# Earlier hand-over steps in the pipelined attention batches: digit counts, output turning and projection, and max-splitting across the Tensor, Scalar and Vector engines

A Trainium2 kernel in raw Bass, reviewed for correctness before it was run.

## The reference

~~~python
import numpy as np
import jax
import jax.numpy as jnp
def _softmax(x, axis=-1):
    return jax.nn.softmax(x, axis=axis)
def _gelu(x):
    return jax.nn.gelu(x, approximate=True)
def _silu(x):
    return jax.nn.silu(x)
def _sigmoid(x):
    return jax.nn.sigmoid(x)
def _layernorm(x, axis=-1, eps=1e-05):
    m = jnp.mean(x, axis=axis, keepdims=True)
    v = jnp.var(x, axis=axis, keepdims=True)
    return (x - m) / jnp.sqrt(v + eps)
def _scatter_add(tgt, idx, src, axis=0):
    return tgt.at[idx].add(src)
def _segment_sum(src, seg, n):
    return jax.ops.segment_sum(src, seg, n)
kernel_name = 'mk_recurrent_d2_jaxref_r8_ea4c8f'
def setup_inputs(seed: int=0):
    np.random.seed(seed)
    _w = jnp.asarray
    def _L0_attn_setup():
        import jax, jax.numpy as jnp
        import numpy as np
        B, S, D_IN, D, H = (2, 256, 128, 128, 16)
        HD = D // H
        key = jax.random.key(seed)
        k1, k2, k3 = jax.random.split(key, 3)
        lim_qkv = float(np.sqrt(6.0 / (D_IN + 3 * D)))
        lim_o = float(np.sqrt(6.0 / (D + D)))
        return {'x': jax.random.normal(k1, (B, S, D_IN), dtype=jnp.float32), 'w_qkv': jax.random.uniform(k2, (3 * D, D_IN), dtype=jnp.float32, minval=-lim_qkv, maxval=lim_qkv), 'b_qkv': jnp.zeros((3 * D,), dtype=jnp.float32), 'w_o': jax.random.uniform(k3, (D, D), dtype=jnp.float32, minval=-lim_o, maxval=lim_o), 'b_o': jnp.zeros((D,), dtype=jnp.float32)}
    _L0_attn_in = _L0_attn_setup()
    def _L0_ffn_setup():
        import jax, jax.numpy as jnp
        import numpy as np
        LN_EPS = 1e-05
        def layer_norm(x, g, b):
            mu = jnp.mean(x, axis=-1, keepdims=True)
            var = jnp.var(x, axis=-1, keepdims=True)
            return (x - mu) / jnp.sqrt(var + LN_EPS) * g + b
        def balanced_assignment(scores):
            T, E = scores.shape
            C = T // E
            taken = jnp.zeros((T,), dtype=bool)
            parts = []
            for e in range(E):
                s = jnp.where(taken, -jnp.inf, scores[:, e])
                _, idx = jax.lax.top_k(s, C)
                parts.append(idx)
                taken = taken.at[idx].set(True)
            return jnp.concatenate(parts)
        key = jax.random.key(seed)
        ks = jax.random.split(key, 4)
        B, S, D, F, E = (4, 256, 128, 512, 8)
        return {'x': jax.random.normal(ks[0], (B, S, D), dtype=jnp.float32), 'centroids': jax.random.normal(ks[1], (E, D), dtype=jnp.float32) * 0.1, 'ln_g': jnp.ones((D,), dtype=jnp.float32), 'ln_b': jnp.zeros((D,), dtype=jnp.float32), 'w1': jax.random.normal(ks[2], (E, D, F), dtype=jnp.float32) * 0.02, 'b1': jnp.zeros((E, F), dtype=jnp.float32), 'w2': jax.random.normal(ks[3], (E, F, D), dtype=jnp.float32) * 0.02, 'b2': jnp.zeros((E, D), dtype=jnp.float32)}
    _L0_ffn_in = _L0_ffn_setup()
    def _L1_attn_setup():
        import jax, jax.numpy as jnp
        import numpy as np
        HEADS = 16
        key = jax.random.key(seed)
        k1, k2, k3, k4 = jax.random.split(key, 4)
        C, T, E = (8, 512, 128)
        D = E // HEADS
        x = jax.random.normal(k1, (C, T, E), dtype=jnp.float32)
        Wq = jax.random.normal(k2, (D, D), dtype=jnp.float32) * (1.0 / np.sqrt(D))
        Wk = jax.random.normal(k3, (D, D), dtype=jnp.float32) * (1.0 / np.sqrt(D))
        Wv = jax.random.normal(k4, (D, D), dtype=jnp.float32) * (1.0 / np.sqrt(D))
        return {'x': x, 'Wq': Wq, 'Wk': Wk, 'Wv': Wv}
    _L1_attn_in = _L1_attn_setup()
    def _L1_ffn_setup():
        import jax, jax.numpy as jnp
        import numpy as np
        E = 8
        D = 128
        H = 256
        TOP_K = 2
        key = jax.random.key(seed)
        k_x, k_g, k_w1, k_w2 = jax.random.split(key, 4)
        B, S = (4, 256)
        inp = {'input': jax.random.normal(k_x, (B, S, D), dtype=jnp.float32), 'Wg': jax.random.normal(k_g, (D, E), dtype=jnp.float32) * 0.02, 'W1': jax.random.normal(k_w1, (E, D, H), dtype=jnp.float32) * 0.02, 'b1': jnp.zeros((E, H), dtype=jnp.float32), 'W2': jax.random.normal(k_w2, (E, H, D), dtype=jnp.float32) * 0.02, 'b2': jnp.zeros((E, D), dtype=jnp.float32)}
        return inp
    _L1_ffn_in = _L1_ffn_setup()
    _d = {'L0_attn_x': _L0_attn_in['x'], 'L0_attn_w_qkv': _L0_attn_in['w_qkv'], 'L0_attn_b_qkv': _L0_attn_in['b_qkv'], 'L0_attn_w_o': _L0_attn_in['w_o'], 'L0_attn_b_o': _L0_attn_in['b_o'], 'L0_ffn_centroids': _L0_ffn_in['centroids'], 'L0_ffn_ln_g': _L0_ffn_in['ln_g'], 'L0_ffn_ln_b': _L0_ffn_in['ln_b'], 'L0_ffn_w1': _L0_ffn_in['w1'], 'L0_ffn_b1': _L0_ffn_in['b1'], 'L0_ffn_w2': _L0_ffn_in['w2'], 'L0_ffn_b2': _L0_ffn_in['b2'], 'L1_attn_Wq': _L1_attn_in['Wq'], 'L1_attn_Wk': _L1_attn_in['Wk'], 'L1_attn_Wv': _L1_attn_in['Wv'], 'L1_ffn_Wg': _L1_ffn_in['Wg'], 'L1_ffn_W1': _L1_ffn_in['W1'], 'L1_ffn_b1': _L1_ffn_in['b1'], 'L1_ffn_W2': _L1_ffn_in['W2'], 'L1_ffn_b2': _L1_ffn_in['b2']}
    _x0 = _d['L0_attn_x']
    _d['L0_attn_x'] = jax.random.normal(jax.random.fold_in(jax.random.key(seed), 1), (16, 256, 128), dtype=_x0.dtype)
    del _x0
    return _d
def reference(L0_attn_x, L0_attn_w_qkv, L0_attn_b_qkv, L0_attn_w_o, L0_attn_b_o, L0_ffn_centroids, L0_ffn_ln_g, L0_ffn_ln_b, L0_ffn_w1, L0_ffn_b1, L0_ffn_w2, L0_ffn_b2, L1_attn_Wq, L1_attn_Wk, L1_attn_Wv, L1_ffn_Wg, L1_ffn_W1, L1_ffn_b1, L1_ffn_W2, L1_ffn_b2):
    def _L0_attn_ref(x, w_qkv, b_qkv, w_o, b_o):
        import jax, jax.numpy as jnp
        import numpy as np
        B, S, D_IN, D, H = (2, 256, 128, 128, 16)
        HD = D // H
        b, s, _ = x.shape
        qkv = jnp.einsum('bsd,ed->bse', x, w_qkv) + b_qkv
        qkv = qkv.reshape(b, s, H, 3 * HD).transpose(0, 2, 1, 3)
        q, k, v = jnp.split(qkv, 3, axis=-1)
        scale = 1.0 / jnp.sqrt(jnp.asarray(HD, dtype=q.dtype))
        logits = jnp.einsum('bhqd,bhkd->bhqk', q, k) * scale
        attn = jax.nn.softmax(logits, axis=-1)
        vals = jnp.einsum('bhqk,bhkd->bhqd', attn, v)
        vals = vals.transpose(0, 2, 1, 3).reshape(b, s, D)
        return jnp.einsum('bsd,ed->bse', vals, w_o) + b_o
    def _L0_ffn_ref(x, centroids, ln_g, ln_b, w1, b1, w2, b2):
        import jax, jax.numpy as jnp
        import numpy as np
        LN_EPS = 1e-05
        def layer_norm(x, g, b):
            mu = jnp.mean(x, axis=-1, keepdims=True)
            var = jnp.var(x, axis=-1, keepdims=True)
            return (x - mu) / jnp.sqrt(var + LN_EPS) * g + b
        def balanced_assignment(scores):
            T, E = scores.shape
            C = T // E
            taken = jnp.zeros((T,), dtype=bool)
            parts = []
            for e in range(E):
                s = jnp.where(taken, -jnp.inf, scores[:, e])
                _, idx = jax.lax.top_k(s, C)
                parts.append(idx)
                taken = taken.at[idx].set(True)
            return jnp.concatenate(parts)
        D = x.shape[-1]
        feat = x.reshape(-1, D)
        T = feat.shape[0]
        E = centroids.shape[0]
        C = T // E
        norm = layer_norm(feat, ln_g, ln_b)
        scores = jax.lax.stop_gradient(norm @ centroids.T)
        sort_by_expert = balanced_assignment(scores)
        routed = feat[sort_by_expert].reshape(E, C, D)
        h = layer_norm(routed, ln_g, ln_b)
        h = jax.nn.gelu(jnp.einsum('ecd,edf->ecf', h, w1) + b1[:, None, :])
        h = jnp.einsum('ecf,efd->ecd', h, w2) + b2[:, None, :]
        out = routed + h
        inv = jnp.zeros((T,), dtype=jnp.int32).at[sort_by_expert].set(jnp.arange(T, dtype=jnp.int32))
        return out.reshape(T, D)[inv].reshape(x.shape)
    def _L1_attn_ref(x, Wq, Wk, Wv):
        import jax, jax.numpy as jnp
        import numpy as np
        HEADS = 16
        C, T, E = x.shape
        H = HEADS
        D = E // H
        xr = x.reshape(C, T, H, D)
        q = jnp.einsum('cthd,ed->cthe', xr, Wq)
        k = jnp.einsum('cthd,ed->cthe', xr, Wk)
        v = jnp.einsum('cthd,ed->cthe', xr, Wv)
        diag_scores = jnp.einsum('cthd,cthd->cth', q, k) / jnp.sqrt(jnp.asarray(E, x.dtype))
        probs = jax.nn.softmax(diag_scores, axis=0)
        vsum = v.sum(axis=1)
        attn = probs[..., None] * vsum[:, None, :, :]
        return attn.reshape(C, T, E)
    def _L1_ffn_ref(input, Wg, W1, b1, W2, b2):
        import jax, jax.numpy as jnp
        import numpy as np
        E = 8
        D = 128
        H = 256
        TOP_K = 2
        logits = jnp.einsum('bsd,de->bse', input, Wg)
        probs = jax.nn.softmax(logits, axis=-1)
        top_vals, top_idx = jax.lax.top_k(probs, TOP_K)
        top_vals = top_vals / jnp.sum(top_vals, axis=-1, keepdims=True)
        onehot = jax.nn.one_hot(top_idx, E, dtype=input.dtype)
        mask = jnp.sum(onehot, axis=2)
        scores = jnp.sum(onehot * top_vals[..., None], axis=2)
        xm = input[None] * jnp.moveaxis(mask, -1, 0)[..., None]
        h = jnp.einsum('ebsd,edh->ebsh', xm, W1) + b1[:, None, None, :]
        h = jax.nn.relu(h)
        y = jnp.einsum('ebsh,ehd->ebsd', h, W2) + b2[:, None, None, :]
        out = jnp.sum(y * jnp.moveaxis(scores, -1, 0)[..., None], axis=0)
        return out
    x = L0_attn_x
    xn = _layernorm(x, axis=-1)
    s = _L0_attn_ref(xn, L0_attn_w_qkv, L0_attn_b_qkv, L0_attn_w_o, L0_attn_b_o)
    g = _silu(_L0_ffn_ref(xn, L0_ffn_centroids, L0_ffn_ln_g, L0_ffn_ln_b, L0_ffn_w1, L0_ffn_b1, L0_ffn_w2, L0_ffn_b2))
    x = x + s * g
    xn = _layernorm(x, axis=-1)
    s = _L1_attn_ref(xn, L1_attn_Wq, L1_attn_Wk, L1_attn_Wv)
    g = _silu(_L1_ffn_ref(xn, L1_ffn_Wg, L1_ffn_W1, L1_ffn_b1, L1_ffn_W2, L1_ffn_b2))
    x = x + s * g
    return x
_drawn_inputs = setup_inputs
def setup_inputs(seed=0):
    import zlib
    import numpy as np
    out = dict(_drawn_inputs(seed))
    spreads = {'L0_attn_b_qkv': (0.0, 0.1),
     'L0_attn_b_o': (0.0, 0.1),
     'L0_ffn_ln_g': (1.0, 0.6),
     'L0_ffn_ln_b': (0.0, 0.8),
     'L0_ffn_b1': (0.0, 0.8),
     'L0_ffn_b2': (0.0, 0.696),
     'L1_ffn_b1': (0.0, 0.79),
     'L1_ffn_b2': (0.0, 0.1)}
    factors = {'L0_ffn_centroids': 4.742,
     'L0_ffn_w1': 8.0,
     'L0_ffn_w2': 7.854,
     'L1_attn_Wq': 4.07,
     'L1_attn_Wk': 3.657,
     'L1_ffn_W1': 2.857}
    for name, (base, spread) in spreads.items():
        noise = np.random.default_rng([zlib.crc32(name.encode()), seed]).standard_normal(out[name].shape)
        drawn = base * np.exp(spread * noise) if base else spread * noise
        out[name] = jnp.asarray(drawn.astype(out[name].dtype))
    for name, factor in factors.items():
        out[name] = (out[name] * factor).astype(out[name].dtype)
    return out
~~~

## The kernel before

This version passed the check below.

Parts that the change does not touch are left out, as marked.

~~~python
from contextlib import ExitStack
import numpy as np
import concourse.bass as bass
from concourse import mybir
F32, BF16, F16 = mybir.dt.float32, mybir.dt.bfloat16, mybir.dt.float16
I32, U32, U16 = mybir.dt.int32, mybir.dt.uint32, mybir.dt.uint16
ALU, ACT, AX = mybir.AluOpType, mybir.ActivationFunctionType, mybir.AxisListType
P = 128
B, S, D = 16, 256, 128
H, HD = 16, 8
TOK = B * S
NT = TOK // P
GT = 4
GN = GT * P
NG = NT // GT
E0, F0 = 8, 512
CAP = TOK // E0
E1, H1 = 8, 256
EPS = 1e-5
REP = 16
ROUNDS = 4
HALF = 65536.0
STEPS = [float(REP ** (ROUNDS - 1 - r)) for r in range(ROUNDS)]
DONE = [sum(STEPS[:r]) for r in range(ROUNDS + 1)]
PIECES = (slice(0, 10), slice(10, H))
COUMINUS_TAT = ((3, 6, 9, 12), (1, 4, 7, 10))
SUM_AFTER = 3
RUNS = ((0, 3), (3, 2), (5, 1))
KROWS = 96
MROW = 96
PACK = {"c_ident": P, "c_sums": 4 * (HD + 1), "c_block": P, "c_thr": 2 * ROUNDS, "c_low": E1 * E1, "w_q": P, "w_k": P, "w_v": P, "w_o": P,
        "cent": E0, "b_qk": 2, "ln_gb": 2, "w_g": E1, "b1m": 2 * E1}
PACK_H = {"c_pick": REP, "c_nge": P, "c_neq": P, "c_tri": P}
STACK = 2
def host_constants():
    p = np.arange(P)
    j = (p % REP).astype(np.float64)
    cols = [(0.5 - j * STEPS[r] + DONE[r]) * unit for unit in (HALF, 1.0) for r in range(ROUNDS)]
    first = (p % REP == 0)[:, None]
    earlier = first & (p[:, None] // REP < p[None, :] // REP)
    sums = np.zeros((P, 4 * (HD + 1)))
    for n in range(4):
        sums[32 * n:32 * n + HD + 1, n * (HD + 1):(n + 1) * (HD + 1)] = np.eye(HD + 1)
    low = np.tril(np.ones((E1, E1)), -1)[None].repeat(P, 0)
    return {
        "c_ident": np.eye(P, dtype=np.float32),
        "c_sums": sums.astype(np.float32),
        "c_block": (p[:, None] // HD == p[None, :] // HD).astype(np.float32),
        "c_thr": np.stack(cols, 1).astype(np.float32),
        "c_pick": (p[:, None] % REP == np.arange(REP)[None]).astype(np.float16),
        "c_nge": (-1.0 * first * np.ones((1, P))).astype(np.float16),
        "c_neq": (1.0 * first - 1.0 * earlier).astype(np.float16),
        "c_tri": (p[:, None] < p[None, :]).astype(np.float16),
        "c_low": low.reshape(P, E1 * E1).astype(np.float32),
    }
class Chain:
    def __init__(self, engine, sem):
        self.engine, self.sem, self.base, self.n = engine, sem, 0, 0
    def link(self, ins):
        ins.then_inc(self.sem, 1)
        self.n += 1
        self.engine.wait_ge(self.sem, self.base + self.n)
    def mark(self, ins):
        ins.then_inc(self.sem, 1)
        self.n += 1
    def need(self):
        self.engine.wait_ge(self.sem, self.base + self.n)
    def loop(self, i, per):
        self.start, self.per, self.base = self.n, per, i * per
    def end(self, rounds):
        assert self.n - self.start == self.per, f"{self.n - self.start} links in a round"
        self.base, self.n = 0, self.start + self.per * rounds
def flat(ap):
    return ap.rearrange("p a n -> p (a n)")
def two_layers(nc, a, out):
    with ExitStack() as ctx:
        def sb(name, shape, dt=F32):
            return ctx.enter_context(nc.sbuf_tensor(name, shape, dt))
        def sem(name):
            return ctx.enter_context(nc.semaphore(name))
        bank = [ctx.enter_context(nc.psum_tensor(f"bank{i}", [P, 512], F32)) for i in range(8)]
        pack, pack_h = sb("pack", [P, sum(PACK.values())]), sb("pack_h", [P, sum(PACK_H.values())], F16)
        def packed(tile, widths, name):
            start = sum(list(widths.values())[:list(widths).index(name)])
            return tile[:, start:start + widths[name]]
        ident, pick_sums, block_mask, thr, low_f, w_q, w_k, w_v, w_o, cent, b_qk, ln_gb, w_g, b1m_f = (
            packed(pack, PACK, n) for n in PACK)
        pick, nge, neq, tri = (packed(pack_h, PACK_H, n) for n in PACK_H)
        low = low_f.rearrange("p (a b) -> p a b", a=E1)
        b1m = b1m_f.rearrange("p (e t) -> p e t", e=E1)
        ident_b, ident_h = sb("ident_b", [P, P], BF16), sb("ident_h", [P, P], F16)
        ones_h, ones_f = sb("ones_h", [P, GN], F16), sb("ones_f", [P, P])
        b_v, b_o = sb("b_v", [P, P]), sb("b_o", [P, P])
# ... lines 94 to 98 left out
        STACKS_END = STACK * 2 * H * S // 2
# ... lines 100 to 126 left out
        T, L, BASE, DIG, QUOTA, MINUS_T = (st[:, i:i + 1] for i in range(6))
# ... lines 128 to 132 left out
        def dram(name, shape, dt=F32):
            return nc.dram_tensor(name, shape, dt).ap()
# ... lines 135 to 208 left out
        W_ALL = 16 * len(first_loads)
        PIECE_LOAD = 16 * 2 * len(RUNS)
        PARTS_STORE = 16 * 3 * 2
        QW = 4 * (HD + 1)
        ROUNDS_A = NG // 2
        PAIRS = (B - 2) // 2
        TX, TZ = (0, 6), (1, 7)
        LT, MX, PV, CNT, TR = (2, 3), (0, 1, 7), 4, 5, 6
        MX_OF = [MX[u % 3] for u in range(15)] + [MX[1]]
        MX_LAG = [min(k for k in range(1, 17) if MX_OF[u - k] == MX_OF[u]) for u in range(16)]
        UNITS = [range(2 + -(-h * 14 // 11), min(16, 2 + -(-(h + 1) * 14 // 11))) if h < 11 else () for h in range(H)]
        E_LOADS = 16 * 5
        EARLY = UNITS[0].stop
        SEARCH_LINKS = 30
        KEY_STORES = 2 * 2
        ENOUGH = float(2 * CAP - TOK)
# ... lines 225 to 370 left out
        def _(act):
            for dst, src in first_loads:
                nc.scalar.dma_start(dst, src).then_inc(w_in, 16)
            act.wait_ge(var_ok, 1)
            nc.scalar.activation(roots, roots, ACT.Sqrt).then_inc(root_ok, 1)
            act.wait_ge(w_in, W_ALL)
            act.sem_inc(sc_evac, 1)
            def turned(g, par):
                act.wait_ge(tr_done, g + 1)
                nc.scalar.activation(xT[:, par], bank[TX[par]][:, :], ACT.Copy)
                nc.scalar.activation(zT[:, par], bank[TZ[par]][:, :], ACT.Identity, bias=ln_gb[:, 1:2],
                                     scale=ln_gb[:, 0:1]).then_inc(t_evac, 1)
            def projected(g, par, more, stored_before):
                act.wait_ge(proj_done, g + 1)
                act.wait_ge(split_done, g + 1)
                if stored_before is not None:
                    act.wait_ge(parts_out[par], stored_before)
                for w in range(2):
                    nc.scalar.activation(qkf[:, par, w], bank[2 + w][:, :], ACT.Identity, bias=b_qk[:, w:w + 1])
                for w in range(2):
                    ins = nc.scalar.activation(parts[:, par, 0, w], bank[2 + w][:, :], ACT.Identity,
                                               bias=b_qk[:, w:w + 1])
                ins.then_inc(qk_evac, 1)
                nc.scalar.activation(sT[:, bass.ds(g * GN, GN)], bank[5][0:E0, :], ACT.Copy).then_inc(sc_evac, 1)
                if more:
                    turned(g + 2, par)
                act.wait_ge(rest1, g + 1)
                nc.scalar.activation(parts[:, par, 1], qkf[:, par], ACT.Copy).then_inc(part2, 1)
            for par in range(2):
                turned(par, par)
            for par in range(2):
                projected(par, par, True, None)
            with act.Fori(1, ROUNDS_A - 1) as i:
                for par in range(2):
                    projected(i * 2 + par, par, True, i * PARTS_STORE)
            for par in range(2):
                projected(NG - 2 + par, par, False, (ROUNDS_A - 1) * PARTS_STORE)
            act.sem_inc(lt_free, 2)
            act.sem_inc(pv_free, 1)
            def keep_o(m, par, quad):
                act.wait_ge(pv_done, m + 9)
                if quad == 0:
                    act.wait_ge(ot_done, m // 4 + 1)
                nc.scalar.activation(o_b[:, par, quad, :], bank[PV][:, 0:S], ACT.Copy).then_inc(pv_free, 1)
            def turn_vals(b):
                act.wait_ge(vt_done, b + 1)
                nc.scalar.activation(vT[:, :, :].rearrange("p a n -> p (a n)"), bank[TR][:, 0:2 * P],
                                     ACT.Copy).then_inc(vt_evac, 1)
            def count(k, half):
                act.wait_ge(thr_ready, k + 1)
                with nc.allow_low_precision(reason="whole numbers up to 512 are exact"):
                    nc.scalar.activation(junk[:, :], (khi, key2)[half][:, :], ACT.Sign, bias=MINUS_T,
                                         accum_out=cnt[:, 0:1]).then_inc(cnt_ready, 1)
            def batch(b, par, before, half=None):
                for h in range(H):
                    if h % 4 == 0:
                        act.wait_ge(pv_done, b * 4 + h // 4 + 7)
                    act.wait_ge(lt_ready, b * H + h + 1)
                    nc.scalar.activation(probs[:, h % 8, :], bank[LT[h % 2]][:, :], ACT.Exp,
                                         scale=float(HD) ** -0.5).then_inc(lt_free, 1)
                    if h % 4 == 0 and h >= 8:
                        keep_o(b * 4 + h // 4 - 2, par, h // 4 - 2)
                    elif h % 4 == 0 and before:
                        keep_o(b * 4 + h // 4 - 2, 1 - par, h // 4 + 2)
                    if half is not None and h in COUMINUS_TAT[half]:
                        count((b - 1) * ROUNDS + COUMINUS_TAT[half].index(h), half)
                    if before and h == 11:
                        turn_vals(b - 1)
            batch(0, 0, False)
            with act.Fori(0, PAIRS) as i:
                batch(i * 2 + 1, 1, True, 0)
                batch(i * 2 + 2, 0, True, 1)
            batch(B - 1, 1, True)
            keep_o(4 * B - 2, 1, 2)
            keep_o(4 * B - 1, 1, 3)
            turn_vals(B - 1)
            act.sem_inc(h_evac, 2)
            def turn_z(e, par):
                act.wait_ge(zt_done, e + 1)
                nc.scalar.activation(nT[:, par], bank[0][:, :], ACT.Identity, bias=ln_gb[:, 1:2],
                                     scale=ln_gb[:, 0:1]).then_inc(nt_ready, 1)
            def expert(e, par, more):
                for ft in range(4):
                    act.wait_ge(h_done, e * 4 + ft + 1)
                    nc.scalar.activation(hT[:, par, ft, :], bank[1 + ft % 2][:, :], ACT.Gelu_apprx_tanh,
                                         bias=b1e[:, par, ft:ft + 1]).then_inc(h_evac, 1)
                if more:
                    turn_z(e + 1, 1 - par)
            turn_z(0, 0)
            with act.Fori(0, E0 // 2 - 1) as i:
                for par in range(2):
                    expert(i * 2 + par, par, True)
            expert(E0 - 2, 0, True)
            expert(E0 - 1, 1, False)
            with act.Fori(0, NG) as g:
                act.wait_ge(gin_ready, g + 1)
                v = routed[:, bass.ds(g * GT, GT), :]
                nc.scalar.activation(v, v, ACT.Silu).then_inc(silu_done, 1)
            act.wait_ge(var1_ok, 1)
            nc.scalar.activation(roots[:, 0:NT], roots[:, 0:NT], ACT.Sqrt).then_inc(root1_ok, 1)
            with act.Fori(0, ROUNDS_A) as i:
                for par in range(2):
                    g = i * 2 + par
                    act.wait_ge(tr1_done, g + 3)
                    act.wait_ge(x1_copied, g + 1)
                    for c in range(2):
                        ins = nc.scalar.activation(x1T[:, par, c * S:(c + 1) * S], bank[0][:, c * S:(c + 1) * S],
                                                   ACT.Copy, accum_out=xsum[:, bass.ds(g * 2 + c, 1)])
                    ins.then_inc(x1_evac, 1)
            act.wait_ge(lg_ready, 1)
            nc.scalar.activation(gl, gl, ACT.Exp).then_inc(exp_done, 1)
            act.wait_ge(lg_ready, 2)
            nc.scalar.activation(ds, ds, ACT.Exp, scale=float(D) ** -0.5).then_inc(exp_done, 1)
            for r in range(B // 4):
                act.wait_ge(vs_mm, 4 * (r + 1))
                nc.scalar.activation(vsum[:, r * 4:(r + 1) * 4, :].rearrange("p c n -> p (c n)"),
                                     bank[3 + r % 2][:, :], ACT.Copy).then_inc(vs_evac, 1)
            act.sem_inc(hm_evac, 2)
            act.sem_inc(gate_done, 2)
            with act.Fori(0, ROUNDS_A) as i:
                for par in range(2):
                    g = i * 2 + par
                    act.wait_ge(sct_done, g + 1)
                    nc.scalar.activation(scT[:, par, :], bank[6][0:E1, :], ACT.Copy).then_inc(sct_evac, 1)
                    for e in range(E1):
                        act.wait_ge(hm_done, (g * E1 + e) + 1)
                        act.wait_ge(ym_done, (g * E1 + e) + 1)
                        for t in range(2):
                            ins = nc.scalar.activation(hm[:, e % 2, t, :], bank[2 * (e % 2) + t][:, :], ACT.Relu,
                                                       bias=b1m[:, e, t:t + 1])
                        ins.then_inc(hm_evac, 1)
                    act.wait_ge(acc_ready, g + 1)
                    nc.scalar.activation(gate[:, par], acc[:, par], ACT.Silu).then_inc(gate_done, 1)
        @block.tensor
        def _(pe):
# ... lines 506 to 538 left out
            def max_unit(b, slot, u):
                for piece in range(2):
                    if 2 * (u // 2) == PIECES[piece].start and u % 2 == 0:
                        pe.wait_ge(stack_in, (2 * b + piece + 1) * PIECE_LOAD)
                if not (isinstance(b, int) and b == 0 and u < MX_LAG[u]):
                    pe.wait_ge(mx_free, b * 16 + u - MX_LAG[u] + 3)
                qt = u % 2
                for n in range(2):
                    h = u // 2 * 2 + n
                    ins = mm(bank[MX_OF[u]][:, n * S:(n + 1) * S], stacks[0:KROWS, slot, 0, h, qt * P:(qt + 1) * P],
                             stacks[0:KROWS, slot, 1, h, :], start=True, stop=True)
                ins.then_inc(mx_ready, 1)
            def logits(b, slot, h):
                pe.wait_ge(lt_free, b * H + h + 1)
                for kt in range(2):
                    ins = mm(bank[LT[h % 2]][:, kt * S:(kt + 1) * S], stacks[0:MROW + 2, slot, 1, h, kt * P:(kt + 1) * P],
                             stacks[0:MROW + 2, slot, 0, h, :], start=True, stop=True)
                ins.then_inc(lt_ready, 1)
            def weigh(m, quad, par, kt):
                if kt == 0:
                    if quad == 0:
                        pe.wait_ge(v_ready, m // 4 + 1)
                    pe.wait_ge(lt_free, m * 4 + 6)
                    pe.wait_ge(pv_free, m + 1)
                for n in range(4):
                    h = quad * 4 + n
                    ins = mm(bank[PV][32 * n:32 * n + 32, 0:S], v_b[:, par, kt, h, :],
                             probs[:, h % 8, kt * S:(kt + 1) * S], start=kt == 0, stop=kt == 1,
                             tile_position=(0, 32 * n))
                if kt == 1:
                    ins.then_inc(pv_done, 1)
            def turn_o(b, par):
                pe.wait_ge(pv_free, b * 4 + 5)
                pe.wait_ge(s_evac, b + 1)
                for qt in range(2):
                    for quad in range(4):
                        ins = mm(bank[TR][:, (qt * 4 + quad) * QW:(qt * 4 + quad + 1) * QW],
                                 o_b[:, par, quad, qt * P:(qt + 1) * P], pick_sums, start=True, stop=True)
                ins.then_inc(ot_done, 1)
            def turn_v(b):
                pe.wait_ge(vals_ready, b + 1)
                for qt in range(2):
                    ins = turn(bank[TR][:, qt * P:(qt + 1) * P], vals[:, qt, :], ident[:, :])
                ins.then_inc(vt_done, 1)
            def project(b):
                pe.wait_ge(vt_evac, b + 1)
                for qt in range(2):
                    ins = mm(bank[TR][:, qt * P:(qt + 1) * P], vT[:, qt, :], w_o[:, :], start=True, stop=True)
                ins.then_inc(s_done, 1)
            def count(k):
                pe.wait_ge(cnt_ready, k + 1)
                mm(bank[CNT][:, 0:REP], cnt[:, 0:1].broadcast_to([P, P]), pick[:, :],
                   start=True, stop=True).then_inc(cnt_sum, 1)
            def turn_max(b):
                pe.wait_ge(nm_ready, b + 1)
                turn(bank[TR][:, :].bitcast(BF16)[:, 6 * P:7 * P], nm[:, :], ident_b[:, :]).then_inc(nm_tr, 1)
            def batch(b, par, before, ahead, ahead2, half=None, e=None):
                pe.wait_ge(nm_in, (b + 1) * 32)
                for h in range(H):
                    logits(b, par, h)
                    if ahead:
                        for u in UNITS[h]:
                            max_unit(b + 1, 1 - par, u)
                    if h % 4 >= 2:
                        if h > 3:
                            weigh(b * 4 + h // 4 - 1, h // 4 - 1, par, h % 4 - 2)
                        elif before:
                            weigh(b * 4 - 1, 3, 1 - par, h % 4 - 2)
                    if half is not None and h - SUM_AFTER in COUMINUS_TAT[half]:
                        count((b - 1) * ROUNDS + COUMINUS_TAT[half].index(h - SUM_AFTER))
                    if before and h == 7:
                        turn_o(b - 1, 1 - par)
                    if before and h == 10:
                        turn_v(b - 1)
                    if before and h == 12:
                        project(b - 1)
                    if ahead and h == 12:
                        turn_max(b + 1)
                if ahead2:
                    for u in range(2):
                        max_unit(b + 2, par, u)
                if half == 1:
                    pe.wait_ge(fin_ready, e + 1)
                    mm(bank[CNT][:, 0:1], nge[:, :], cnt[:, 1:2], start=True, stop=False)
                    mm(bank[CNT][:, 0:1], neq[:, :], cnt[:, 2:3], start=False, stop=True).then_inc(fin_sum, 1)
            for u in range(16):
                max_unit(0, 0, u)
            turn_max(0)
            for u in range(2):
                max_unit(1, 1, u)
            batch(0, 0, False, True, True)
            with pe.Fori(0, PAIRS - 1) as i:
                batch(i * 2 + 1, 1, True, True, True, 0, i)
                batch(i * 2 + 2, 0, True, True, True, 1, i)
            batch(B - 3, 1, True, True, True, 0, PAIRS - 1)
            batch(B - 2, 0, True, True, False, 1, PAIRS - 1)
            batch(B - 1, 1, True, False, False)
            for kt in range(2):
                weigh(4 * B - 1, 3, 1, kt)
            pe.wait_ge(eid_ready, PAIRS)
            for c in range(GT):
                ins = turn(bank[CNT][:, :].bitcast(F16)[:, c * P:(c + 1) * P], eid[:, c * P:(c + 1) * P], ident_h[:, :])
            ins.then_inc(eid_tr, 1)
            pe.wait_ge(hot_ready, 1)
            hot_f = hot[:, :, :].rearrange("p e t -> p (e t)")
            mm(bank[0][:, 0:E0 * NT], tri[:, :], hot_f, start=True, stop=True)
            mm(bank[1][:, 0:E0 * NT], ones_h[:, 0:P], hot_f, start=True, stop=True).then_inc(pos_mm, 1)
            turn_o(B - 1, 1)
            turn_v(B - 1)
            project(B - 1)
            def turn_rows(e, par, round_):
                pe.wait_ge(e_in[par], (round_ + 1) * E_LOADS)
                for t in range(GT):
                    ins = turn(bank[0][:, t * P:(t + 1) * P], zl[:, par, t, :], ident[:, :])
                ins.then_inc(zt_done, 1)
            def expert(e, par, round_, more):
                pe.wait_ge(nt_ready, e + 1)
                for ft in range(4):
                    pe.wait_ge(h_evac, e * 4 + ft + 1)
                    mm(bank[1 + ft % 2][:, :], w1e[:, par, ft * P:(ft + 1) * P], nT[:, par],
                       start=True, stop=True).then_inc(h_done, 1)
                if more:
                    turn_rows(e + 1, 1 - par, round_ + par)
                pe.wait_ge(h_evac, e * 4 + 6)
                pe.wait_ge(y_evac, e + 1)
                for t in range(GT):
                    for ft in range(4):
                        ins = mm(bank[3 + par][:, t * P:(t + 1) * P], hT[:, par, ft, t * P:(t + 1) * P],
                                 w2e[:, par, ft, :], start=ft == 0, stop=ft == 3)
                ins.then_inc(y_done, 1)
            pe.wait_ge(pos_ready, 1)
            pe.wait_ge(pv_free, 4 * B + 1)
            turn_rows(0, 0, 0)
            with pe.Fori(0, E0 // 2 - 1) as i:
                for par in range(2):
                    expert(i * 2 + par, par, i, True)
            expert(E0 - 2, 0, E0 // 2 - 1, True)
            expert(E0 - 1, 1, E0 // 2 - 1, False)
            pe.wait_ge(s_evac, B + 1)
            mm(bank[6][:, 0:P], wqkv8[:, 0, :], wqkv8[:, 1, :], start=True, stop=True)
            mm(bank[6][:, P:2 * P], wqkv8[:, 2, :], wqkv8[:, 3, :], start=True, stop=True).then_inc(w8_done, 1)
            pe.sem_inc(tr1_done, 2)
            pe.wait_ge(w8_evac, 2)
# ... lines 682 to 739 left out
        def _(dve):
# ... lines 741 to 811 left out
            def row_max(b, u):
                dve.wait_ge(mx_ready, b * 16 + u + 1)
                hp, qt = u // 2, u % 2
                return v.tensor_reduce(mx[:, 2 * hp:2 * hp + 2, qt],
                                       bank[MX_OF[u]][:, :].rearrange("p (h k) -> p h k", h=2),
                                       AX.X, ALU.max).then_inc(mx_free, 1)
            def split_max(b):
                dve.wait_ge(mx_free, b * 16 + 18)
                mx_f, hi, lo = mx[:, :, :].rearrange("p h c -> p (h c)"), nm[:, 0:2 * H], nm[:, 2 * H:4 * H]
# ... lines 821 to 823 left out
            def keep_max(b):
                dve.wait_ge(nm_tr, b + 1)
                if not (isinstance(b, int) and b == 0):
                    dve.wait_ge(nm_in, b * 32)
                v.tensor_copy(nmT[:, :], bank[TR][:, :].bitcast(BF16)[:, 6 * P:7 * P]).then_inc(nm_evac, 1)
            def values(b):
# ... lines 830 to 838 left out
                ins.then_inc(vals_ready, 1)
            def keep_s(b):
                dve.wait_ge(s_done, b + 1)
                for qt in range(2):
# ... lines 843 to 847 left out
                v.tensor_copy(BASE, thr[:, 1:2])
                v.memset(L, 0.0)
                v.scalar_tensor_tensor(khi[:, :], flat(keys[:, 0, bass.ds(e, 1), :]), HALF, avail[:, :],
                                       ALU.mult, ALU.mult).then_inc(thr_ready, 1)
            def begin_low(e, k):
                v.tensor_copy(MINUS_T, thr[:, ROUNDS:ROUNDS + 1])
                v.tensor_copy(BASE, thr[:, ROUNDS + 1:ROUNDS + 2])
                ch.link(v.tensor_scalar(QUOTA, L, -1.0, -DONE[ROUNDS] * HALF, ALU.mult, ALU.add))
                v.memset(L, 0.0)
                v.scalar_tensor_tensor(key2[:, :], khi[:, :], QUOTA, flat(keys[:, 1, bass.ds(e, 1), :]),
                                       ALU.subtract, ALU.add).then_inc(thr_ready, 1)
                dve.wait_ge(thr_ready, k + 1)
            def next_digit(k, r, half):
                w = (HALF, 1.0)[half] * STEPS[r]
                dve.wait_ge(cnt_sum, k + 1)
                ch.link(v.tensor_scalar(junk16[:, :], bank[CNT][:, 0:REP], ENOUGH, None, ALU.is_ge, ALU.add,
                                        accum_out=DIG))
                if r < ROUNDS - 1:
                    v.scalar_tensor_tensor(MINUS_T, DIG, -w, BASE, ALU.mult, ALU.add).then_inc(thr_ready, 1)
                ch.link(v.scalar_tensor_tensor(L, DIG, -w, L, ALU.mult, ALU.add))
                if r < ROUNDS - 2:
                    col = half * ROUNDS + r + 2
                    ch.link(v.tensor_tensor(BASE, L, thr[:, col:col + 1], ALU.add))
            def choose(e, beside=()):
                units = iter(beside)
                def unit():
                    for b, u in [next(units, (None, None))]:
                        if u is not None:
                            row_max(b, u)
                ch.link(v.tensor_scalar(T, L, -1.0, -DONE[ROUNDS], ALU.mult, ALU.add))
                v.tensor_scalar(ge[:, :], key2[:, :], T, None, ALU.is_ge, ALU.add, accum_out=cnt[:, 1:2])
                v.tensor_scalar(eq[:, :], key2[:, :], T, None, ALU.is_equal, ALU.add,
                                accum_out=cnt[:, 2:3]).then_inc(fin_ready, 1)
                unit()
                dve.wait_ge(fin_ready, e + 1)
                ch.mark(v.tensor_tensor_scan(pre[:, :], ones_h[:, :], eq[:, :], 0.0, ALU.mult, ALU.add))
                unit()
                dve.wait_ge(fin_sum, e + 1)
                ch.link(v.tensor_scalar(QUOTA, bank[CNT][:, 0:1], float(CAP), None, ALU.add))
                v.scalar_tensor_tensor(pre[:, :], pre[:, :], QUOTA, eq[:, :], ALU.is_gt, ALU.mult)
                ch.mark(v.tensor_tensor(avail[:, :], avail[:, :], ge[:, :], ALU.subtract))
                unit()
                ch.need()
                ch.mark(v.tensor_tensor(avail[:, :], avail[:, :], pre[:, :], ALU.add))
                unit()
                ch.need()
                v.tensor_tensor(eid[:, :], eid[:, :], avail[:, :], ALU.add).then_inc(eid_ready, 1)
            def make_keys():
                dve.wait_ge(score_in, 16 * 2)
                bits = key_f[:, :].bitcast(I32)
                flip = key2[:, 0:S].bitcast(I32)
                ch.link(v.tensor_scalar(flip, bits, 31, -2147483648, ALU.arith_shift_right, ALU.bitwise_or))
                ch.link(v.tensor_tensor(flip, flip, bits, ALU.bitwise_xor))
                halves = key2[:, 0:S].bitcast(U16).rearrange("p (f w) -> p w f", w=2)
                v.tensor_copy(key_h[:, 1, :], halves[:, 0, :])
                v.tensor_copy(key_h[:, 0, :], halves[:, 1, :]).then_inc(key_ready, 1)
            def batch(b, before, ahead, ahead2, half=None, e=None):
                for h in range(H):
                    if ahead and h:
                        for u in UNITS[h]:
                            row_max(b + 1, u)
                    if half == 0 and h == 0:
                        begin_high(e)
                    if half is not None and h - SUM_AFTER in COUMINUS_TAT[half]:
                        r = COUMINUS_TAT[half].index(h - SUM_AFTER)
                        next_digit((b - 1) * ROUNDS + r, r, half)
                    if before and h == 8:
                        values(b - 1)
                    if ahead and h == 11:
                        split_max(b + 1)
                    if ahead and h == 12:
                        keep_max(b + 1)
                    if before and h == 13:
                        keep_s(b - 1)
                if half == 0:
                    begin_low(e, b * ROUNDS)
                units = [(b + 2, u) for u in range(EARLY)] if ahead2 else []
                if half == 1:
                    choose(e, units)
                else:
                    for unit in units:
                        row_max(*unit)
            for u in range(16):
                row_max(0, u)
            split_max(0)
            keep_max(0)
            for u in range(EARLY):
                row_max(1, u)
            make_keys()
            batch(0, False, True, True)
            dve.wait_ge(keys_in, 16 * NG)
            with dve.Fori(0, PAIRS - 1) as i:
                ch.loop(i, SEARCH_LINKS)
                batch(i * 2 + 1, True, True, True, 0, i)
                batch(i * 2 + 2, True, True, True, 1, i)
            ch.end(PAIRS - 1)
            batch(B - 3, True, True, True, 0, PAIRS - 1)
            batch(B - 2, True, True, False, 1, PAIRS - 1)
            batch(B - 1, True, False, False)
            dve.wait_ge(eid_tr, 1)
            ch.link(v.tensor_copy(eidT[:, :].rearrange("p (g c) -> p c g", c=GT),
                                  bank[CNT][:, :].bitcast(F16)[:, 0:GT * P].rearrange(
                                      "p (c g j) -> p c g j", c=GT, j=REP)[:, :, :, 0]))
            for e in range(E0):
                ins = v.tensor_scalar(hot[:, e, :], eidT[:, :], float(e), None, ALU.is_equal)
            ins.then_inc(hot_ready, 1)
            dve.wait_ge(v_ready, B)
            v.tensor_tensor(routed[:, :, :], xn_all[:, :, :], rstd2[:, :].unsqueeze(2).broadcast_to([P, NT, D]),
                            ALU.mult).then_inc(z_ready, 1)
            dve.wait_ge(pos_mm, 1)
            ch.link(v.tensor_copy(posa[:, :], bank[1][:, 0:E0 * NT]))
            ch.link(v.tensor_tensor_scan(tot[:, :], ones_h[:, 0:E0 * NT], posa[:, :], 0.0, ALU.mult, ALU.add))
            ch.link(v.tensor_tensor(posa[:, :], tot[:, :], posa[:, :], ALU.subtract))
            ch.link(v.tensor_tensor(posa[:, :], bank[0][:, 0:E0 * NT], posa[:, :], ALU.add))
            ch.link(v.tensor_tensor(posa[:, :], posa[:, :], hot[:, :, :].rearrange("p e t -> p (e t)"), ALU.mult))
            ch.link(v.tensor_reduce(pos_f[:, :], posa[:, :].rearrange("p (e t) -> p t e", e=E0), AX.X, ALU.add))
            v.tensor_copy(pos[:, :], pos_f[:, :]).then_inc(pos_ready, 1)
            values(B - 1)
            keep_s(B - 1)
            dve.sem_inc(y_evac, 2)
            def expert(e, par):
                dve.wait_ge(y_done, e + 1)
                dve.wait_ge(ffn_out, (e + 1) * 16)
                v.tensor_tensor(ho[:, par], bank[3 + par][:, :].rearrange("p (t n) -> p t n", t=GT),
                                b2e[:, par].unsqueeze(1).broadcast_to([P, GT, D]), ALU.add).then_inc(y_evac, 1)
            with dve.Fori(0, E0 // 2) as i:
                for par in range(2):
                    expert(i * 2 + par, par)
            dve.wait_ge(w8_done, 1)
            v.tensor_tensor(bd_a[:, :], bank[6][:, 0:P], block_mask[:, :], ALU.mult).then_inc(w8_evac, 1)
            v.tensor_tensor(bd_v[:, :], bank[6][:, P:2 * P], block_mask[:, :], ALU.mult).then_inc(w8_evac, 1)
            dve.wait_ge(gathered, 16 * NT)
            with dve.Fori(0, NG) as g:
                at = bass.ds(g * GT, GT)
                v.tensor_tensor(routed[:, at, :], routed[:, at, :], xn_all[:, at, :], ALU.add).then_inc(gin_ready, 1)
            with dve.Fori(0, NG) as g:
                at = bass.ds(g * GT, GT)
                ch.loop(g, 2)
                dve.wait_ge(silu_done, g + 1)
                ch.link(v.tensor_tensor(s_all[:, at, :], s_all[:, at, :], routed[:, at, :], ALU.mult))
# ... lines 988 to 1081 left out
_INS = ["x", "pack", "pack_h", "b_v", "b_o", "w1", "b1", "w2", "b2", "w8", "w1m", "w2m", "b2m"]
def kernel(**inputs):
# ... lines 1084 to 1088 left out
    rep = lambda m: np.tile(m, (1, H))
# ... lines 1090 to 1113 left out
    for name in _INS:
        t = np.ascontiguousarray(lay[name])
        arrays[f"in_{name}"] = t
        aps[name] = nc.dram_tensor(f"in_{name}", t.shape, mybir.dt.from_np(t.dtype), kind="ExternalInput").ap()
    out = nc.dram_tensor("out_0", (TOK, D), F32, kind="ExternalOutput").ap()
# ... lines 1119 to 1122 left out
~~~

## The change

Each attention batch carries side work for its neighbours: finishing the previous batch's output (turn, normalise, turn, project, keep), preparing the next batch's row maxima, and advancing a digit search for the balanced assignment. The change moves these stages one or two heads earlier. A digit's sum now follows its count by two heads instead of three. The projected rows are kept as soon as they are due, before the next maxima are picked up, so every chain finishes further from the end of the batch and leaves fewer stalls there.

~~~diff
--- before.py
+++ after.py
@@ -23,9 +23,9 @@
 STEPS = [float(REP ** (ROUNDS - 1 - r)) for r in range(ROUNDS)]
 DONE = [sum(STEPS[:r]) for r in range(ROUNDS + 1)]
 PIECES = (slice(0, 10), slice(10, H))
 COUMINUS_TAT = ((3, 6, 9, 12), (1, 4, 7, 10))
-SUM_AFTER = 3
+SUM_AFTER = 2
 RUNS = ((0, 3), (3, 2), (5, 1))
 KROWS = 96
 MROW = 96
 PACK = {"c_ident": P, "c_sums": 4 * (HD + 1), "c_block": P, "c_thr": 2 * ROUNDS, "c_low": E1 * E1, "w_q": P, "w_k": P, "w_v": P, "w_o": P,
@@ -433,9 +433,9 @@
                     elif h % 4 == 0 and before:
                         keep_o(b * 4 + h // 4 - 2, 1 - par, h // 4 + 2)
                     if half is not None and h in COUMINUS_TAT[half]:
                         count((b - 1) * ROUNDS + COUMINUS_TAT[half].index(h), half)
-                    if before and h == 11:
+                    if before and h == 9:
                         turn_vals(b - 1)
             batch(0, 0, False)
             with act.Fori(0, PAIRS) as i:
                 batch(i * 2 + 1, 1, True, 0)
@@ -605,15 +605,15 @@
                         elif before:
                             weigh(b * 4 - 1, 3, 1 - par, h % 4 - 2)
                     if half is not None and h - SUM_AFTER in COUMINUS_TAT[half]:
                         count((b - 1) * ROUNDS + COUMINUS_TAT[half].index(h - SUM_AFTER))
-                    if before and h == 7:
+                    if before and h == 6:
                         turn_o(b - 1, 1 - par)
-                    if before and h == 10:
+                    if before and h == 9:
                         turn_v(b - 1)
-                    if before and h == 12:
+                    if before and h == 11:
                         project(b - 1)
-                    if ahead and h == 12:
+                    if ahead and h == 11:
                         turn_max(b + 1)
                 if ahead2:
                     for u in range(2):
                         max_unit(b + 2, par, u)
@@ -910,16 +910,16 @@
                         begin_high(e)
                     if half is not None and h - SUM_AFTER in COUMINUS_TAT[half]:
                         r = COUMINUS_TAT[half].index(h - SUM_AFTER)
                         next_digit((b - 1) * ROUNDS + r, r, half)
-                    if before and h == 8:
+                    if before and h == 7:
                         values(b - 1)
+                    if ahead and h == 10:
+                        split_max(b + 1)
+                    if before and h == 11:
+                        keep_s(b - 1)
                     if ahead and h == 11:
-                        split_max(b + 1)
-                    if ahead and h == 12:
                         keep_max(b + 1)
-                    if before and h == 13:
-                        keep_s(b - 1)
                 if half == 0:
                     begin_low(e, b * ROUNDS)
                 units = [(b + 2, u) for u in range(EARLY)] if ahead2 else []
                 if half == 1:
~~~

## The check

The check is the build for the chip, then a run in the instruction-level simulator with its race detector on. The run must end, and the outputs must be finite and agree with the reference within bounds. The ways it can end:

A. it passes
B. a data race: two accesses to the same memory (SBUF, PSUM or DRAM) that nothing orders, a PSUM bank conflict among them
C. a semaphore race: a wait that different increments can meet, or an increment or clear that is not ordered with a wait and can change what the wait sees
D. deadlock or hang: instructions wait on each other for ever, whether the build finds the cycle, the simulator stops, or the run times out
E. NaN or inf turns up in an output or on the way
F. wrong values: finite, but they differ from the reference by more than the check allows
G. a read of memory that was never written or still holds another tile's data, or an access out of bounds
H. the build refuses the kernel: no space, an operand or instruction that the hardware rules do not allow, or a check of the builder such as low-precision accumulation
I. the chip stops the program with an error

## The review, before the run

**Bank `TR` (6), highest risk.** Eight users share it in the batches.
- `turn_o` writes fp32 columns 0:288, which `values` presumably reads.
- `turn_v` writes 0:256, which ACT's `turn_vals` reads.
- `project` writes 0:256, which DVE's `keep_s` reads.
- `turn_max` writes bf16 768:896, that is fp32 384:448.
- `keep_max` reads that last range.

The first hand-overs stay closed. `turn_v` waits `vals_ready`, `turn_vals` waits `vt_done`, and `project` waits `vt_evac`. The next `turn_o` waits `s_evac`.

The end of the chain is different. At h == 11 the PE issues `project(b - 1)` and then `turn_max(b + 1)`, whose only wait is `nm_ready`. `split_max(b + 1)` meets that wait at DVE h == 10.

Before the change, DVE ran `keep_max` first. Its `dve.wait_ge(nm_tr, b + 1)` proved that both PE writes were over before `keep_s` read the bank.

Now `keep_s(b - 1)` runs first, on `dve.wait_ge(s_done, b + 1)` alone. That covers `project`, but not the `turn_max` queued directly behind it. `nm_ready` comes from before `keep_s`, so it does not hold `turn_max` back either. Nothing orders the DVE read of bank 6 against the PE write of bank 6.

The columns are disjoint (0:256 against 384:448), so no byte is corrupted by address. Both accesses cover all partitions, however. The Trainium skill's PSUM page says that two engines on one bank and quadrant collide even at different columns.

Timing does not save it. If `nm_ready` is already met, the transpose follows the projection while `s_done` is waking DVE. If `nm_ready` is late, both start together. This first occurs in batch 1, inside the first pass of the `PAIRS` loop.

**`keep_max` against the next `turn_o`: safe.** `s_evac` no longer covers `keep_max`. The next PE batch starts with `pe.wait_ge(nm_in, (b + 1) * 32)`, whose DMA must follow the evacuation of `nmT`.

**Row maxima: safe.** `UNITS[10]` is unit 15. DVE calls `row_max` at the top of h == 10, before `split_max` in the same step. `mx_free` therefore reaches 16 units plus its offset of 2. PE's unit 15 waits only for unit 13, which DVE reads at h == 8.

**`turn_o` at h == 6: no new stall cycle.** It needs `pv_free >= 4b + 1`. The `weigh(4b, ...)` just before it already waits for that value, and ACT supplies it at h == 4 from the `weigh` finished at PE h == 3.

**Output chain: no deadlock.** PE turns at 6, DVE takes values at 7, PE turns at 9, ACT evacuates at 9, PE projects at 11, DVE keeps at 11. ACT's wait at h == 9 needs PE h == 9, whose logits need only exp 7. PE h == 11 needs exp 9, which precedes `turn_vals`.

**Digit search: no deadlock.** The first half counts at 3, 6, 9, 12 and sums at 5, 8, 11, 14. The second half counts at 1, 4, 7, 10 and sums at 3, 6, 9, 12. Each next ACT count comes one head after DVE's digit, and every sum falls inside the 16 heads. There are still four digits per half, so `SEARCH_LINKS` and the `k` indices hold. `cnt` is rewritten only after `cnt_sum` and `thr_ready`.

**SBUF reuse: safe.** `vals`, `vT`, `nm` and `nmT` keep the same producer and consumer waits. `o_b` is freed earlier by `ot_done`, which only helps.

**Numerics, shapes and space:** unchanged.

The stack loads and the GpSimd block are not shown. A proxy wait on a moved semaphore there cannot be excluded, but head progress is the natural thing for them to wait on.

**Least trust:** `keep_s` placed before `keep_max` at h == 11. The main doubt is whether the detector judges by bank or by bytes.

A 0.29, B 0.62, C 0.02, D 0.03, E 0.01, F 0.01, G 0.01, H 0.005, I 0.005

Forecast: B.

## The result

The version failed with a data race.

~~~text
PsumBankConflict: PSUM bank conflict (core 0): DVE READ(bank6) and the earlier PE WRITE(bank6) both use PSUM bank 6, partitions 0-31, and nothing orders them: the earlier instruction is PE instruction #338 and engine DVE is only synchronized with PE instructions through #337. Two engines may not access one 2048-byte PSUM bank within the same 32-partition quadrant at the same time, reads included and whether or not their bytes overlap (here partitions 0-127 on PE and 0-127 on DVE): the bank is one single-ported RAM per partition and the hardware does not arbitrate. On trn2 the NEFF runs to completion and NRT reports TRAINIUM_NC_ERROR_TYPE_PSUM_COLLISION (NRT_EXEC_COMPLETED_WITH_ERR, code 1004), a colliding read can return corrupted data and a colliding Activation or DVE write is mostly dropped; measured for every pairing of a PE write, an Activation read or write and a DVE read or write in one block, clean across quadrants and across banks. Order the two with a semaphore wait, or put them on different banks. (neuron-cc's scheduler fences such pairs, in a pass concourse does not run; Tile serializes the accesses to each PSUM bank.)
Prior Instruction I-2075 :  PE Matmult wait:S[nm_ready]>=R[PE_tmp_2072] out=[dt.bfloat16@bank6_set+768:[[1024, 128], [1, 128]]] in=[dt.bfloat16@ident_b_set:[[128, 128], [1, 128]], dt.bfloat16@nm_set:[[128, 128], [1, 128]]] start_tensor_calc=True stop_tensor_calc=True is_transpose=True tile_size=(128, 128) tile_position=(0, 0)  update:S[nm_tr]++1
Current Instruction I-3990 : DVE TensorTensor out=[dt.float32@s_all_set:R[DVE_tmp_3997][[4096, 128], [1, 128]]] in=[dt.float32@bank6_set:[[512, 128], [1, 128]], dt.float32@b_o_set:[[128, 128], [1, 128]]] op=AluOpType.add 
~~~

## The repair

A later version passed the same check. Against the failing version:

~~~diff
--- before.py
+++ after.py
@@ -909,22 +909,22 @@
                     if half == 0 and h == 0:
                         begin_high(e)
                     if half is not None and h - SUM_AFTER in COUMINUS_TAT[half]:
                         r = COUMINUS_TAT[half].index(h - SUM_AFTER)
                         next_digit((b - 1) * ROUNDS + r, r, half)
                     if before and h == 7:
                         values(b - 1)
                     if ahead and h == 10:
                         split_max(b + 1)
+                    if ahead and h == 11:
+                        keep_max(b + 1)
                     if before and h == 11:
                         keep_s(b - 1)
-                    if ahead and h == 11:
-                        keep_max(b + 1)
                 if half == 0:
                     begin_low(e, b * ROUNDS)
                 units = [(b + 2, u) for u in range(EARLY)] if ahead2 else []
                 if half == 1:
                     choose(e, units)
                 else:
                     for unit in units:
                         row_max(*unit)
             for u in range(16):
~~~

## Why

**The lines.** In each batch with both `before` and `ahead`, PE at h == 11 runs `project(b - 1)` and then `turn_max(b + 1)`. Both write bank 6, since `TR` is 6. `project` fills fp32 columns 0:256 and its last matmul raises `s_done`. `turn_max` then writes bf16 columns 6 * P = 768 to 896, which are fp32 columns 384:448, and raises `nm_tr`.

At the same step DVE ran `keep_s(b - 1)` and only afterwards `keep_max(b + 1)`. `keep_s` opens with `dve.wait_ge(s_done, b + 1)`. That wait proves the projection is complete. It says nothing of the transpose issued behind it.

**How the message arises.** The prior instruction waits on `nm_ready`, writes `bank6_set+768`, is a transpose and updates `nm_tr`, so it is the matmul of `turn_max`. The current instruction adds `bank6_set` to `b_o_set` into `s_all_set`, so it is an addition of `keep_s`.

The tool places the transpose at PE #338 and says DVE is synchronized only through #337. That matches a wait on `s_done` from the matmul just ahead of the transpose. The wait that would have covered #338, `dve.wait_ge(nm_tr, b + 1)` in `keep_max`, came later in DVE's stream.

PE's own wait on `nm_ready` does not help. It orders the transpose after the split maxima, which DVE finishes at h == 10, before `keep_s`. Nothing makes the transpose wait for `keep_s`.

The columns do not overlap and the rule does not need them to. Both accesses cover partitions 0-127 of one bank. The tool names 0-31, one of the quadrants they share.

Before the change, DVE ran `keep_max` at h == 12 and `keep_s` at h == 13. The wait on `nm_tr` therefore also guarded the read in `keep_s`, though no line says so. The change swapped the two and lost that guard.

**The repair.** It moves the two lines of `keep_max(b + 1)` above `keep_s(b - 1)`, both still at h == 11. DVE now passes `nm_tr` before it reads the projection. Both PE writes precede that increment in PE order, so both are over. The next write shown to bank 6 is the next `turn_o`, which waits for `s_evac`, expected after `keep_s`.

This is a cure. The transpose and the read are ordered by a semaphore wait on the transpose itself, and no check was relaxed.

**What had nothing to do with it.** The repair leaves `SUM_AFTER = 2`, `turn_vals` at 9, `turn_o` at 6, `turn_v` at 9, `values` at 7 and `split_max` at 10, and that version passes. Moving `project` and `turn_max` to 11 is harmless too: the repair keeps both there and changes the DVE order alone.

**Not settled.** The register-held wait and the register-held `s_all` offset point to a batch inside the loop, but not to a batch or a trip. The lines that raise `nm_ready` and `s_evac` are left out above; their place is inferred from the waits. No run shows what the swap costs or gains in time.

## On a chip

It can do harm: the Trainium skill's PSUM page says that two engines on one bank and 32-partition quadrant at once raise a collision error, even at disjoint columns, and that colliding reads mostly return wrong data, which here would be the attention output kept in `s_all`. Whether the transpose and the read actually overlap in time on a chip is not shown; the code merely leaves them free to.

## The review in hindsight

The review was right in letter and cause. The deciding step was to list the users of bank 6 within the batches and ask what `dve.wait_ge(s_done, b + 1)` covers: "That covers `project`, but not the `turn_max` queued directly behind it." It also saw that the old order had borrowed the guard from `keep_max`, and that separate columns do not excuse a shared bank. The tool names the same pair.

One supporting sentence is loose for the first half of a pair. "If `nm_ready` is late, both start together" skips what stands between on DVE. In the first half of a pair the digits are summed at heads 5, 8, 11 and 14, so `next_digit`, with its wait on `cnt_sum`, runs between `split_max` and `keep_s`. The conclusion does not depend on it, because the absence of an ordering wait is enough.

It kept 0.29 for a pass, with its main doubt being whether the detector judges by bank or by bytes. The message answers that: "reads included and whether or not their bytes overlap".

## What to carry to other kernels

When two steps on one engine change places, check what the wait of the step that used to come first was also guarding for the other. For each read of a PSUM bank, find every access that another engine may have issued, or may yet issue, to that bank and quadrant while the read runs, and require a wait that orders each of them against the read; a wait for the write whose data is read may not cover the others. Disjoint columns do not help; on trn2 the unit to order by is the bank and the 32-partition quadrant.
